# A change to a kernel

A Trainium2 kernel in raw Bass. Each change is traced through the code before it is run; then its result is given, and at the end why.

## The inputs

From the reference program:

~~~python
kernel_name = 'mk_decoder_preln_d1_seqx_r4_a85ea0'
~~~

The reference program's inputs, by name, type and shape:

~~~text
x: float32 [16, 128, 256]
ctx_1024: float32 [16, 128, 256]
L0_attn_Wq: float32 [256, 1024]
L0_attn_Wk: float32 [256, 1024]
L0_attn_Wv: float32 [256, 1024]
L0_attn_Wr: float32 [1024, 256]
L0_xattn_w_q: float32 [256, 1024]
L0_xattn_w_k: float32 [256, 1024]
L0_xattn_w_v: float32 [256, 1024]
L0_xattn_w_o: float32 [1024, 256]
L0_ffn_w_in: float32 [1024, 256]
L0_ffn_w_out: float32 [256, 512]
L0_ffn_w1: float32 [1024, 256]
L0_ffn_w2: float32 [8, 256, 512]
L0_ffn_wg: float32 [2, 256]
L0_ffn_we: float32 [8, 256]
L0_ffn_gb: float32 [2]
L0_ffn_eb: float32 [8]
~~~

## The kernel

This version passes the check below. Parts that the changes do not touch are left out, as marked.

~~~python
from contextlib import ExitStack
import concourse.bass as bass
from concourse import mybir
F32 = mybir.dt.float32
F32R = mybir.dt.float32r
ACT = mybir.ActivationFunctionType
ALU = mybir.AluOpType
AX = mybir.AxisListType
P = 128
B, S, D = 16, 128, 256
HEADS, HD = 16, 64
INNER = HEADS * HD
# ... lines 13 to 15 left out
NG = GROUPS + NE
# ... lines 17 to 21 left out
TPG = 4
GT = TPG * P
NGRP = B // TPG
KT = D // P
PAIRS = HEADS // 2
# ... lines 27 to 36 left out
BUFS = 3
HSLOTS = 12
def build(nc, x, ctxT, wq, wk, wv, wr, xq, xk, xv, xr, w1, win, wout, w2, wgate, bgate, out):
    ctx = ExitStack()
    with ctx:
# ... lines 42 to 49 left out
        ident = sb("ident", [P, P])
# ... lines 51 to 60 left out
        psS, psW, psT, psA = ps("psS"), ps("psW"), ps("psT"), ps("psA")
# ... lines 62 to 72 left out
        zT_mm, z_hi, z_lo = sem("zT_mm"), sem("z_hi"), sem("z_lo")
        qk_mm, q_copied, k_copied = sem("qk_mm"), sem("q_copied"), sem("k_copied")
        v_mm, v_copied = sem("v_mm"), sem("v_copied")
        s_seen = sem("s_seen")
        s_mm, min_done, exp_done, recip_done, prob_done = (
            sem("s_mm"), sem("min_done"), sem("exp_done"), sem("recip_done"), sem("prob_done"))
        pT_mm, pT0_copied, pT1_copied = sem("pT_mm"), sem("pT0_copied"), sem("pT1_copied")
        oT_mm, oT_hi, oT_lo = sem("oT_mm"), sem("oT_hi"), sem("oT_lo")
        proj_mm, res_done = sem("proj_mm"), sem("res_done")
        gate_mm, gate_biased, gate_T, gate_copied, gate_step, gate_exp = (
# ... lines 83 to 100 left out
        def flat(ap):
            return ap.rearrange("p a b -> p (a b)")
# ... lines 103 to 106 left out
        def product(o, lhs, rhs, start, stop, **kw):
            (lh, ll), (rh, rl) = lhs, rhs
            nc.tensor.matmul(o, lh, rl, start=start, stop=False, **kw)
            nc.tensor.matmul(o, lh, rh, start=False, stop=False, **kw)
            return nc.tensor.matmul(o, ll, rh, start=False, stop=stop, **kw)
        def ln_stats(dve, g, row_g, loaded=()):
            for t in range(TPG):
                if loaded:
                    dve.wait_ge(loaded[t], 16)
                nc.vector.bn_stats(bnst[:, t, :], row_tile(row_g, t)).then_inc(bn_done, 1)
            dve.wait_ge(bn_done, (g + 1) * TPG)
            dve.sem_inc(bn_seen, 1)
            for t in range(TPG):
                nc.vector.bn_aggr(mv[:, t, :], bnst[:, t, :]).then_inc(mv_done, 1)
        def ln_rows(dve, g, row_g):
            dve.wait_ge(rstd_done, g + 1)
            if not (isinstance(g, int) and g == 0):
                dve.wait_ge(zT_mm, g * KT)
            for t in range(TPG):
                nc.vector.tensor_scalar(z[:, t, :], row_tile(row_g, t), mv[:, t, 0:1], rstd[:, t:t + 1],
                                        ALU.subtract, ALU.mult).then_inc(z_done, 1)
# ... lines 128 to 132 left out
        def ln_rows_pool(pool, g, row_g, tiles):
            if 0 in tiles:
                pool.wait_ge(rstd_done, g + 1)
                pool.wait_ge(zT_mm, g * KT)
                pool.sem_inc(rstd_seen, 1)
            for t in tiles:
                nc.gpsimd.tensor_tensor(z[:, t, :], row_tile(row_g, t), mv[:, t, 0:1].broadcast_to([P, D]),
                                        ALU.subtract).then_inc(z_centred, 1)
            pool.wait_ge(z_centred, g * TPG + tiles[-1] + 1 - TPG)
# ... lines 142 to 163 stand in the diff
            for i in range(2):
                half = flat(xres[:, bass.ds((G - sub * NGRP) * TPG + 2 * i, 2), :])
                r = nc.vector.tensor_tensor(half, psA[:, i, :], half, ALU.add)
            r.then_inc(res_done, 1)
        L0 = 2 * NGRP
        ORDER = (1, 2, 0, 3)
        def gate_logits(pe, n, z_g, bank):
            pe.wait_ge(z_lo, (n + L0 + 1) * KT)
            for k in range(KT):
                mm = product(psW[0:NG, bank, :], (gws[0][:, k, :], gws[1][:, k, :]), (z_g[0][:, k, :], z_g[1][:, k, :]),
                             k == 0, k == KT - 1)
            mm.then_inc(gate_mm, 1)
        def gate_bias(act, n, dst, bank):
            act.wait_ge(gate_mm, n + 1)
            nc.scalar.activation(dst[0:NG, :], psW[0:NG, bank, :], ACT.Identity, bias=gbias[:, 0:1]).then_inc(gate_biased, 1)
        def gate_transposes(pe, n, src):
            pe.wait_ge(gate_biased, n + 1)
            for t in range(TPG):
                c = (ORDER[n] * TPG + t) * NG
                tr = nc.tensor.transpose(psW[:, 1, c:c + NG], src[0:NG, t * P:(t + 1) * P], ident[0:NG, 0:NG])
            tr.then_inc(gate_T, 1)
# ... lines 185 to 188 left out
        w1s = [sb(f"w1_{n}", [P, KT, 2 * HID], F32R) for n in ("hi", "lo")]
        graw = sb("graw", [P, KT, NG])
        gbias = sb("gbias", [NG, 1])
        gws = [sb(f"gw_{n}", [P, KT, NG], F32R) for n in ("hi", "lo")]
# ... lines 193 to 200 left out
        def wait_lo(eng, name):
            before = PIECES[:PIECES.index(name) + 1]
            by_pool = sum(n in BY_POOL for n in before)
            if name in BY_POOL:
                eng.wait_ge(w_lo_pool, by_pool)
            else:
                eng.wait_ge(w_lo, len(before) - by_pool)
# ... lines 208 to 216 left out
        def weights_lo(dve, n, dst, hi, scale=1.0):
            dve.wait_ge(w_hi, n + 1)
            nc.vector.scalar_tensor_tensor(dst, piece(n, dst.shape), scale, hi.bitcast(F32),
                                           ALU.mult, ALU.subtract).then_inc(w_lo, 1)
        def weights_lo_pool(pool, n, dst, hi):
            pool.wait_ge(w_hi, n + 1)
            nc.gpsimd.tensor_tensor(dst, piece(n, dst.shape), hi.bitcast(F32), ALU.subtract).then_inc(w_lo_pool, 1)
# ... lines 224 to 226 left out
        z_of = {1: z1, 2: z2, 0: (zhi, zlo)}
# ... lines 228 to 232 left out
        before = sb("before", [P, P], F32R)
# ... lines 234 to 244 left out
        with att:
            def ab(name, shape, dt=F32):
                return sb(name, shape, dt, att)
# ... lines 248 to 251 left out
            craw = stage[:, 2, CHUNK // 2:].rearrange("p (k t) -> p k t", k=KT)
            chi = ab("chi", [P, KT, GT], F32R)
            clo = ab("clo", [P, KT, GT], F32R)
            q = ab("q", [P, GT])
# ... lines 256 to 266 stand in the diff
            def columns(w, src, c, scale):
                return (k_rows(src)[:, :, c], wh[w][:, :, c], wl[w][:, :, c], scale)
# ... lines 269 to 278 left out
            pieces += [(k_rows(w1)[:, :, c], w1s[0][:, :, c], w1s[1][:, :, c], 1.0) for c in (lower, upper)]
            pieces += [(k_rows(win), wq_hi[:], wq_lo[:], 1.0)]
            late_sources = [k_rows(wout)]
# ... lines 282 to 292 stand in the diff
            def swaps(G, j):
                return [(PIECES.index(n), n in BY_POOL) for n in SWAPS.get((G, j), ())] if isinstance(G, int) else []
            block = att.enter_context(nc.Block())
            @block.sync
            def _(sp):
# ... lines 298 to 312 left out
                sp.dma_start(hs.rearrange("(t p) d -> p t d", p=P),
                             above[:].unsqueeze(1).broadcast_to([P, NT, HID])).then_inc(slots_zero, 16)
# ... lines 315 to 327 left out
            def _(pool):
                nc.gpsimd.memset(ident[:], 0.0).then_inc(zeroed, 1)
# ... lines 330 to 339 left out
                def step(G, j, after):
                    s = G * PAIRS + j
# ... lines 342 to 348 stand in the diff
                        pool.wait_ge(c_hi, G + 2 - NGRP)
                        nc.gpsimd.tensor_tensor(flat(clo[:]), flat(craw), flat(chi[:]).bitcast(F32),
                                                ALU.subtract).then_inc(c_lo, 1)
                    if j == LN_AT:
# ... lines 353 to 359 stand in the diff
                        ln_rows_pool(pool, G + 1, G + 1 - after * NGRP, range(t, t + 2))
                    for n, by_pool in swaps(G, j):
                        _, hi, lo, _ = pieces[n]
                        if by_pool:
                            weights_lo_pool(pool, n, lo, hi)
# ... lines 365 to 398 left out
            def _(act):
# ... lines 400 to 403 left out
                def split_context(cg):
                    act.wait_ge(ctx_in, (cg + 1) * 16)
                    nc.scalar.activation(flat(chi[:]), flat(craw), ACT.Copy).then_inc(c_hi, 1)
                def q_copy(G, j):
                    act.wait_ge(qk_mm, 2 * (G * PAIRS + j) + 1)
                    nc.scalar.activation(q[:], psW[:, Q, :], ACT.Copy).then_inc(q_copied, 1)
                def v_copy(G, half, t, bank):
# ... lines 411 to 453 stand in the diff
                        _, hi, _, scale = pieces[n]
                        weights_hi(act, n, hi, scale)
                    if isinstance(G, int) and (G, j) == GATE_AT:
                        act.wait_ge(gate_in, 32)
                        nc.scalar.activation(gws[0][:], graw[:], ACT.Copy).then_inc(g_hi, 1)
# ... lines 459 to 472 stand in the diff
                    for j in range(PEEL, PAIRS):
                        step(G, j, 0)
# ... lines 475 to 480 left out
                with act.Fori(NGRP, 2 * NGRP - 1) as G:
                    for j in range(PEEL, PAIRS):
                        step(G, j, 1)
                    for j in range(PEEL):
                        step(G + 1, j, 1)
# ... lines 486 to 515 stand in the diff
                            dve.sem_inc(s_seen, 1)
                            for n in range(TPG):
                                sc = psS[:, i, n * P:(n + 1) * P]
                                m = nc.vector.tensor_tensor_reduce(sc, sc, mask[:], 1.0, LARGE, ALU.add, ALU.min,
                                                                   nmin[:, i * TPG + n:i * TPG + n + 1])
                        else:
# ... lines 522 to 534 stand in the diff
                        ln_stats(dve, G + 1, row_g)
                    for i in range(2):
                        dve.wait_ge(exp_done, 2 * s + i + 1)
                        r = slice(i * TPG, (i + 1) * TPG)
# ... lines 539 to 557 stand in the diff
                            weights_lo(dve, n, lo, hi, scale)
                    if isinstance(G, int) and (G, j) == GATE_AT:
                        dve.wait_ge(g_hi, 1)
                        nc.vector.tensor_tensor(gws[1][:], graw[:], gws[0][:].bitcast(F32),
                                                ALU.subtract).then_inc(g_lo, 1)
                def first_lo(n):
                    weights_lo(dve, n, pieces[n][2], pieces[n][1], pieces[n][3])
                dve.sem_inc(res_done, 1)
# ... lines 566 to 575 stand in the diff
                for g in range(1, NGRP):
                    dve.wait_ge(x_in[g - 1], 16)
# ... lines 578 to 586 left out
                with dve.Fori(NGRP, 2 * NGRP - 1) as G:
                    for j in range(PEEL, PAIRS):
                        step(G, j, 1, causal=False)
                    for j in range(PEEL):
# ... lines 591 to 606 stand in the diff
                        g = G + j // PAIRS
# ... lines 608 to 628 stand in the diff
                    c = slice(half * HC, (half + 1) * HC)
                    r = slice(t * P, (t + 1) * P)
                    for k in range(KT):
# ... lines 632 to 645 stand in the diff
                    if not first:
                        pe.wait_ge(exp_done, 2 * s)
                    for b in range(TPG):
                        c = slice(b * P, (b + 1) * P)
                        for h, r in enumerate(head_rows):
                            mm = nc.tensor.matmul(psS[:, h, c], q[r, c], kt[r, c], start=True, stop=True,
# ... lines 652 to 734 stand in the diff
                    for j in range(PEEL, PAIRS):
                        step(0, G, j, 0)
# ... lines 737 to 742 left out
                with pe.Fori(NGRP, 2 * NGRP - 1) as G:
                    for j in range(PEEL, PAIRS):
                        step(1, G, j, 1)
                    for j in range(PEEL):
# ... lines 747 to 769 stand in the diff
            def fb(name, shape, dt=F32):
                return sb(name, shape, dt, ffn)
            wouts = hi_lo("wout", [P, HT, D], ffn)
# ... lines 773 to 775 left out
            zs = [z_of[0], z_of[1], z_of[2], z3]
# ... lines 777 to 819 left out
            Y_BANKS = [psT[:, 0, 0:D], psT[:, 1, 0:D], psW[:, 1, 0:D]]
# ... lines 821 to 833 left out
            ROUND = (range(0, 3 * TPG), range(3 * TPG, B))
# ... lines 835 to 885 left out
            def _(act):
# ... lines 887 to 894 left out
                def split(name):
# ... lines 896 to 899 left out
                    nc.scalar.activation(hids[0][:, m, :], silu[:, u % 2, :], ACT.Copy).then_inc(h_hi, 1)
                def w2_hi_part(i):
                    k, c = W2_PARTS[i]
                    act.wait_ge(w2_in[k], 16)
                    nc.scalar.activation(w2s[0][:, k, c], w2s[1][:, k, c].bitcast(F32), ACT.Copy).then_inc(w2_hi, 1)
                def exps(r):
                    tiles = slice(ROUND[r][0], ROUND[r][-1] + 1)
                    act.wait_ge(gate_step, r * GSTEPS + 4)
                    nc.scalar.activation(flat(probs[:, tiles, :]), flat(logits[:, tiles, :]), ACT.Exp).then_inc(gate_exp, 1)
                    act.preload_act_table(ACT.Silu)
# ... lines 910 to 916 stand in the diff
                unit(3)
                unit(4)
                act.preload_act_table(ACT.Exp)
# ... lines 920 to 936 left out
                def expert_hi(i):
# ... lines 938 to 940 left out
                    nc.scalar.activation(flat(hT(0, i)), T_BANKS[i % BUFS], ACT.Copy).then_inc(hT_hi, 1)
                def copy_rows(i):
# ... lines 943 to 945 left out
                    nc.scalar.activation(y_rows(i), Y_BANKS[i % BUFS], ACT.Copy).then_inc(y_copied, 1)
# ... lines 947 to 958 left out
            def _(dve):
# ... lines 960 to 969 left out
                def of_round(r):
                    tiles = slice(ROUND[r][0], ROUND[r][-1] + 1)
                    by_group = [t[:, tiles, GROUPS:NG].rearrange("p t (g e) -> p t g e", g=GROUPS) for t in (logits, probs)]
                    return tiles, logits[:, tiles, 0:GROUPS], by_group[0], probs[:, tiles, 0:GROUPS], by_group[1]
                def gate_maxima(r):
                    tiles, lg, le, _, _ = of_round(r)
# ... lines 976 to 981 left out
                def gate_ranks(r, between=None):
                    tiles, _, _, pg, pe4 = of_round(r)
# ... lines 984 to 1031 left out
                def logits_copy(r):
                    dve.wait_ge(gate_T, (NGRP - 1, NGRP)[r])
                    first, behind = ROUND[r][0], ROUND[r][-1] + 1
                    nc.vector.tensor_copy(flat(logits[:, first:behind, :]),
                                          psW[:, 1, first * NG:behind * NG]).then_inc(gate_copied, 1)
                def unit(u):
                    name = UNITS[u]
                    dve.wait_ge(silu_done, u + 1)
                    if name[0] == "H":
                        T = int(name[1:])
# ... lines 1042 to 1049 left out
                def split(name):
# ... lines 1051 to 1105 left out
                def add_shared(g):
# ... lines 1107 to 1110 left out
                    for i in range(2):
                        half = flat(xres[:, g * TPG + 2 * i:g * TPG + 2 * i + 2, :])
                        nc.vector.tensor_tensor(half, psA[:, i, :], half, ALU.add).then_inc(shared_added, 1)
                def add_routed(i):
                    T = OUT_ORDER[i]
# ... lines 1116 to 1125 left out
                dve.wait_ge(res_done, L0 + 1)
                ln_stats(dve, 3 + L0, 3)
                unit(0)
                logits_copy(0)
# ... lines 1130 to 1136 stand in the diff
                gate_ranks(0, between=3)
                logits_copy(1)
# ... lines 1139 to 1164 left out
                for i in range(NT):
                    dve.wait_ge(hT_hi, i + 1)
                    nc.vector.tensor_tensor(flat(hT(1, i)), T_BANKS[i % BUFS], flat(hT(0, i)).bitcast(F32),
                                            ALU.subtract).then_inc(hT_lo, 1)
# ... lines 1169 to 1186 left out
            def _(pe):
                def unit(name):
# ... lines 1189 to 1195 stand in the diff
                        pe.wait_ge(y_copied, NT)
                    if name[0] == "H":
                        T = int(name[1:])
                        for half in range(2):
                            for k in range(KT):
                                mm = token_half(pair, zs[T // TPG], T % TPG, half, k)
                    else:
# ... lines 1203 to 1205 left out
                        for half in range(2):
                            c = slice(half * HID + m * P, half * HID + (m + 1) * P)
                            for k in range(KT):
                                mm = product(pair[:, half, :], (wins[0][:, k, c], wins[1][:, k, c]),
                                             (zs[g][0][:, k, :], zs[g][1][:, k, :]), k == 0, k == KT - 1)
                    mm.then_inc(ab_mm, 1)
                def shared_out(g):
# ... lines 1213 to 1216 left out
                    else:
                        pe.wait_ge(res_done, L0 + 1)
                    for k in range(HT):
                        pe.wait_ge(h_lo, n * HT + k + 1)
                        for t in range(TPG):
                            r = slice(t * P, (t + 1) * P)
                            mm = product(psA[:, t // 2, (t % 2) * D:(t % 2 + 1) * D], (hids[0][:, k, r], hids[1][:, k, r]),
                                         (wouts[0][:, k, :], wouts[1][:, k, :]), k == 0 and t % 2 == 0, k == HT - 1,
                                         skip_group_check=True)
                    mm.then_inc(shared_mm, 1)
                def slot_counts():
# ... lines 1228 to 1230 left out
                    for t in range(B):
                        mm = nc.tensor.matmul(slots_ps[:, t + 1:B + 1, :], ones[:],
                                              sel[:, t, :].unsqueeze(1).broadcast_to([P, B - t, NE]), start=False,
                                              stop=t == B - 1, skip_group_check=True)
                    mm.then_inc(slot_mm, 1)
# ... lines 1236 to 1242 stand in the diff
                gate_transposes(pe, 3, logitsT)
                unit("H9")
# ... lines 1245 to 1262 left out
                def offset_of(i):
                    return pe.value_load(offsets[0:1, i:i + 1], min_val=0, max_val=(NE - 1) * D)
                def expert(i, offset):
                    pe.wait_ge(hT_lo, i + 1)
                    if i >= BUFS:
                        pe.wait_ge(y_copied, i - BUFS + 1)
                    for k in range(HT):
                        mm = product(Y_BANKS[i % BUFS], (hT(0, i)[:, k, :], hT(1, i)[:, k, :]),
                                     tuple(w[:, k, bass.ds(offset, D)] for w in w2s), k == 0, k == HT - 1)
                    mm.then_inc(y_mm, 1)
                pe.wait_ge(h_done, BEHIND)
                pe.wait_ge(experts_known, 1)
                pe.wait_ge(w2_lo, len(W2_PARTS))
# ... lines 1276 to 1285 stand in the diff
                        shared_out(0)
                    if name == "S20":
# ... lines 1288 to 1316 left out
~~~

## The check

Each version is built for the chip and then run in the instruction-level simulator with its race detector on. The run must end, and the outputs must be finite and agree with the reference within bounds. A version can fail by a data race, a semaphore race, a deadlock, NaN or inf, wrong values, a read of memory that it has not written, or a refusal by the build. The simulator fills memory that was never written with NaN and refuses most reads of bytes that still belong to an earlier tile.

## Change 1, to the kernel above

~~~diff
--- before.py
+++ after.py
@@ -142,22 +142,26 @@
             for t in tiles:
                 nc.gpsimd.tensor_tensor(z[:, t, :], z[:, t, :], rstd[:, t:t + 1].broadcast_to([P, D]),
                                         ALU.mult).then_inc(z_done, 1)
-        def z_transposes(pe, g, banks):
+        Z_MIXED = ((1, psT[:, 0, :]), (0, psW[:, 0, :]))
+        Z_FIRST = ((1, psW[:, 0, :]), (0, psT[:, 0, :]))
+        Z_IN_T = ((1, psT[:, 0, :]), (0, psT[:, 1, :]))
+        Z_IN_W = ((1, psW[:, 0, :]), (0, psW[:, 1, :]))
+        def z_transposes(pe, g, halves):
             pe.wait_ge(z_done, (g + 1) * TPG)
-            for k in range(KT):
+            for k, bank in halves:
                 for t in range(TPG):
-                    mm = nc.tensor.transpose(banks[:, k, t * P:(t + 1) * P], z[:, t, k * P:(k + 1) * P], ident[:])
+                    mm = nc.tensor.transpose(bank[:, t * P:(t + 1) * P], z[:, t, k * P:(k + 1) * P], ident[:])
                 mm.then_inc(zT_mm, 1)
-        def z_split_hi(act, g, banks, hi=None):
+        def z_split_hi(act, g, halves, hi=None):
             hi = zhi if hi is None else hi
-            for k in range(KT):
-                act.wait_ge(zT_mm, g * KT + k + 1)
-                nc.scalar.activation(hi[:, k, :], banks[:, k, :], ACT.Copy).then_inc(z_hi, 1)
-        def z_split_lo(dve, g, banks, split=None):
+            for n, (k, bank) in enumerate(halves):
+                act.wait_ge(zT_mm, g * KT + n + 1)
+                nc.scalar.activation(hi[:, k, :], bank, ACT.Copy).then_inc(z_hi, 1)
+        def z_split_lo(dve, g, halves, split=None):
             hi, lo = split or (zhi, zlo)
-            for k in range(KT):
-                dve.wait_ge(z_hi, g * KT + k + 1)
-                nc.vector.tensor_tensor(lo[:, k, :], banks[:, k, :], hi[:, k, :].bitcast(F32),
+            for n, (k, bank) in enumerate(halves):
+                dve.wait_ge(z_hi, g * KT + n + 1)
+                nc.vector.tensor_tensor(lo[:, k, :], bank, hi[:, k, :].bitcast(F32),
                                         ALU.subtract).then_inc(z_lo, 1)
         def residual(dve, G, sub):
             dve.wait_ge(proj_mm, (G + 1) * PAIRS)
@@ -256,11 +260,11 @@
             kt = ab("kt", [P, GT])
             v = ab("v", [P, TPG, INNER])
             nmin = ab("nmin", [P, TPG * 2])
-            prob = ab("prob", [P, TPG * 2, P])
+            prob = [ab(f"prob{n}", [P, TPG * 2, P]) for n in range(2)]
             psums = ab("psums", [P, TPG * 2])
             rsum = ab("rsum", [P, TPG * 2])
             pT = ab("pT", [P, 2, GT])
-            oT = [ab(f"oT_{n}", [P, 2, TPG, P], F32R) for n in ("hi", "lo")]
+            oT = [ab(f"oT_{n}", [P, TPG, P], F32R) for n in ("hi", "lo")]
             Q, K, V = 0, 1, 2
             HC, HP = INNER // 2, PAIRS // 2
             lower, upper = slice(0, HC), slice(HC, INNER)
@@ -282,11 +286,13 @@
             SWAPS = {(0, 0): ("wq upper", "wr lower"), (0, 1): ("wk upper",), (0, 2): ("wr upper",),
                      (NGRP - 1, 3): ("xq lower",), (NGRP - 1, 4): ("xk lower",), (NGRP - 1, 5): ("xv lower",),
                      (NGRP - 1, 7): ("xv upper",), (NGRP, 0): ("xr lower", "xq upper"), (NGRP, 1): ("xk upper",),
-                     (NGRP, 2): ("xr upper",), (2 * NGRP - 1, 3): ("w1 lower",), (2 * NGRP - 1, 5): ("w1 upper",)}
+                     (NGRP, 3): ("xr upper",), (2 * NGRP - 1, 3): ("w1 lower",), (2 * NGRP - 1, 5): ("w1 upper",)}
             assert len(pieces) == PIECES.index("wout")
             STEPS = 2 * NGRP * PAIRS
             PEEL = 3
             LN_AT = PEEL
+            V_AT = 2
+            ZT_AT = PAIRS - 2
             GATE_AT = (2 * NGRP - 1, 4)
             N_CONST = 4
             head_rows = [slice(h * HD, (h + 1) * HD) for h in range(2)]
@@ -342,7 +348,7 @@
                     for i in range(2):
                         pool.wait_ge(recip_done, 2 * s + i + 1)
                         r = slice(i * TPG, (i + 1) * TPG)
-                        nc.gpsimd.tensor_tensor(prob[:, r, :], prob[:, r, :],
+                        nc.gpsimd.tensor_tensor(prob[j % 2][:, r, :], prob[j % 2][:, r, :],
                                                 rsum[:, r].unsqueeze(2).broadcast_to([P, TPG, P]),
                                                 ALU.mult).then_inc(prob_done, 1)
                     if j == PAIRS - 2 and after == 1:
@@ -353,7 +359,7 @@
                         ln_scale(pool, G + 1)
                     if after == 2 and j == LN_AT + 1:
                         ln_scale(pool, L0 + 1)
-                    if after == 2 and j == PAIRS - 2:
+                    if after == 2 and j == PAIRS - 1:
                         ln_scale(pool, L0 + 2)
                     if after < 2 and j in (LN_AT + 1, LN_AT + 2):
                         t = (j - LN_AT - 1) * 2
@@ -411,43 +417,45 @@
                     act.wait_ge(v_mm, G * 2 * TPG + half * TPG + t + 1)
                     nc.scalar.activation(v[:, t, half * HC:(half + 1) * HC], psW[:, bank, :], ACT.Copy).then_inc(v_copied, 1)
                 def pT_copy(s):
-                    act.wait_ge(pT_mm, 2 * s - 1)
+                    act.wait_ge(pT_mm, 2 * s + 1)
                     nc.scalar.activation(pT[:, 0, :], psT[:, 0, :], ACT.Copy).then_inc(pT0_copied, 1)
-                def oT_split(s, parity):
-                    act.wait_ge(oT_mm, s)
-                    nc.scalar.activation(flat(oT[0][:, parity, :, :]), psT[:, 1, :], ACT.Copy).then_inc(oT_hi, 1)
-                def step(G, j, after, depth=2):
+                def oT_split(s):
+                    act.wait_ge(oT_mm, s + 1)
+                    nc.scalar.activation(flat(oT[0][:]), psW[:, 1, :], ACT.Copy).then_inc(oT_hi, 1)
+                def step(G, j, after, depth=3):
                     s = G * PAIRS + j
+                    if depth > 2:
+                        oT_split(s - 3)
                     if depth > 1:
-                        oT_split(s - 1, j % 2)
-                    if depth > 0:
-                        pT_copy(s)
+                        pT_copy(s - 2)
                     for i in range(2):
                         act.wait_ge(min_done, 2 * s + i + 1)
-                        if depth > 0:
-                            act.wait_ge(pT_mm, 2 * s + i - 1)
+                        if i == 0 and depth > 1:
+                            act.wait_ge(pT_mm, 2 * (s - 1))
                         for n in range(i * TPG, (i + 1) * TPG):
-                            e = nc.scalar.activation(prob[:, n, :], flat(psS[:])[:, n * P:(n + 1) * P], ACT.Exp,
+                            e = nc.scalar.activation(prob[j % 2][:, n, :], flat(psS[:])[:, n * P:(n + 1) * P], ACT.Exp,
                                                      bias=nmin[:, n:n + 1], scale=-1.0, accum_out=psums[:, n:n + 1])
                         e.then_inc(exp_done, 1)
                         if i == 0 and (j + 1 < PAIRS or after < 2):
                             q_copy(G, j + 1)
                         elif i == 0:
                             gate_bias(act, 0, q, 0)
-                            gate_bias(act, 1, kt, 1)
                     if j == PAIRS - 2 and after == 1:
                         act.wait_ge(qk_mm, 2 * (s + 2))
                         split_context(G + 1 - NGRP)
-                    if 1 <= j <= TPG:
-                        v_copy(G, 1, j - 1, 0)
-                    if after < 2 and j == PAIRS - 2:
-                        z_split_hi(act, G + 1, psW)
-                    if after == 2 and j >= PAIRS - 3:
-                        n = j - (PAIRS - 3)
-                        z_split_hi(act, L0 + n, psW, z_of[ORDER[n]][0])
+                    if depth < 2:
+                        for t in (2 * j, 2 * j + 1):
+                            v_copy(0, 0, t, (t + 1) % 2)
+                    if V_AT <= j < V_AT + TPG:
+                        v_copy(G, 1, j - V_AT, 0)
+                    if after < 2 and j == ZT_AT:
+                        z_split_hi(act, G + 1, Z_MIXED)
+                    if after == 2 and j >= ZT_AT:
+                        n = j - ZT_AT
+                        z_split_hi(act, L0 + n, (Z_MIXED, Z_IN_T)[n], z_of[ORDER[n]][0])
                     if j == PAIRS - 1 and after < 2:
                         for t in range(TPG):
-                            v_copy(G + 1, 0, t, t % 2)
+                            v_copy(G + 1, 0, t, (t + 1) % 2)
                     for n, _ in swaps(G, j):
                         if n == N_ATT - 1:
                             act.wait_ge(proj_mm, NGRP * PAIRS)
@@ -459,14 +467,11 @@
                 def first_hi(n):
                     weights_hi(act, n, pieces[n][1], pieces[n][3])
                 first_hi(Q)
-                z_split_hi(act, 0, psW)
+                z_split_hi(act, 0, Z_FIRST)
                 first_hi(K)
+                q_copy(0, 0)
                 first_hi(V)
-                q_copy(0, 0)
-                for t in range(TPG):
-                    v_copy(0, 0, t, t % 2)
-                    if t == 0:
-                        first_hi(3)
+                first_hi(3)
                 for j in range(PEEL):
                     step(0, j, 0, depth=j)
                 with act.Fori(0, NGRP - 1) as G:
@@ -486,30 +491,34 @@
                 for j in range(PEEL, PAIRS):
                     step(2 * NGRP - 1, j, 2)
                 act.preload_act_table(ACT.Silu)
-                oT_split(STEPS - 1, 0)
-                pT_copy(STEPS)
+                oT_split(STEPS - 3)
+                pT_copy(STEPS - 2)
+                gate_bias(act, 1, kt, 0)
+                oT_split(STEPS - 2)
+                pT_copy(STEPS - 1)
                 act.wait_ge(qk_mm, 2 * STEPS)
                 weights_hi(act, N_ATT + 2, wq_hi[:])
+                oT_split(STEPS - 1)
+                z_split_hi(act, L0 + 2, Z_IN_T, z_of[ORDER[2]][0])
                 gate_bias(act, 2, logitsT, 0)
-                oT_split(STEPS, 1)
             @block.vector
             def _(dve):
                 def k_copy(G, j):
                     dve.wait_ge(qk_mm, 2 * (G * PAIRS + j) + 2)
                     nc.vector.tensor_copy(kt[:], psW[:, K, :]).then_inc(k_copied, 1)
                 def pT_copy(s):
-                    dve.wait_ge(pT_mm, 2 * s)
+                    dve.wait_ge(pT_mm, 2 * s + 2)
                     nc.vector.tensor_copy(pT[:, 1, :], psT[:, 1, :]).then_inc(pT1_copied, 1)
-                def oT_split(s, parity):
-                    dve.wait_ge(oT_hi, s)
-                    nc.vector.tensor_tensor(flat(oT[1][:, parity, :, :]), psT[:, 1, :],
-                                            flat(oT[0][:, parity, :, :]).bitcast(F32), ALU.subtract).then_inc(oT_lo, 1)
-                def step(G, j, after, causal=True, depth=2, sub=0):
+                def oT_split(s):
+                    dve.wait_ge(oT_hi, s + 1)
+                    nc.vector.tensor_tensor(flat(oT[1][:]), psW[:, 1, :], flat(oT[0][:]).bitcast(F32),
+                                            ALU.subtract).then_inc(oT_lo, 1)
+                def step(G, j, after, causal=True, depth=3, sub=0):
                     s = G * PAIRS + j
                     row_g = G + 1 - after * NGRP
+                    if depth > 2:
+                        oT_split(s - 3)
                     for i in range(2):
-                        if i and depth > 1:
-                            oT_split(s - 1, j % 2)
                         dve.wait_ge(s_mm, 2 * s + i + 1)
                         r = slice(i * TPG, (i + 1) * TPG)
                         if causal:
@@ -522,13 +531,14 @@
                             m = nc.vector.tensor_reduce(nmin[:, r], psS[:, i, :].rearrange("p (n k) -> p n k", k=P),
                                                         AX.X, ALU.min)
                         m.then_inc(min_done, 1)
-                    if after == 2 and j >= LN_AT:
-                        n = {LN_AT: 0, LN_AT + 1: 1, PAIRS - 2: 2, PAIRS - 1: 3}.get(j, 0)
-                        if j > LN_AT and n:
-                            ln_rows(dve, L0 + n - 1, ORDER[n - 1])
+                    if depth > 1:
+                        pT_copy(s - 2)
+                    if after == 2:
+                        if j == LN_AT + 1:
+                            ln_rows(dve, L0, ORDER[0])
                         if j == LN_AT:
-                            dve.wait_ge(res_done, NGRP + ORDER[n] + 2)
-                            ln_stats(dve, L0 + n, ORDER[n])
+                            dve.wait_ge(res_done, NGRP + ORDER[0] + 2)
+                            ln_stats(dve, L0, ORDER[0])
                     elif j == LN_AT:
                         if after:
                             dve.wait_ge(res_done, (G + 2 - NGRP if isinstance(G, int) else NGRP) + 1)
@@ -539,19 +549,20 @@
                         nc.vector.reciprocal(rsum[:, r], psums[:, r]).then_inc(recip_done, 1)
                         if i == 0 and (j + 1 < PAIRS or after < 2):
                             k_copy(G, j + 1)
-                        if i == 0 and depth > 0:
-                            pT_copy(s)
-                    if after == 2 and j in (LN_AT + 1, PAIRS - 2):
-                        n = 1 if j == LN_AT + 1 else 2
-                        dve.wait_ge(res_done, NGRP + ORDER[n] + 2)
-                        ln_stats(dve, L0 + n, ORDER[n])
-                    if j == 1 and not (isinstance(G, int) and G == 0):
+                    if after == 2 and j == LN_AT + 1:
+                        dve.wait_ge(res_done, NGRP + ORDER[1] + 2)
+                        ln_stats(dve, L0 + 1, ORDER[1])
+                    if j == 2 and not (isinstance(G, int) and G == 0):
                         residual(dve, G - 1, sub)
-                    if after < 2 and j == PAIRS - 2:
-                        z_split_lo(dve, G + 1, psW)
-                    if after == 2 and j >= PAIRS - 3:
-                        n = j - (PAIRS - 3)
-                        z_split_lo(dve, L0 + n, psW, z_of[ORDER[n]])
+                    if after < 2 and j == ZT_AT:
+                        z_split_lo(dve, G + 1, Z_MIXED)
+                    if after == 2 and j >= ZT_AT:
+                        n = j - ZT_AT
+                        z_split_lo(dve, L0 + n, (Z_MIXED, Z_IN_T)[n], z_of[ORDER[n]])
+                        ln_rows(dve, L0 + n + 1, ORDER[n + 1])
+                        if n == 0:
+                            dve.wait_ge(res_done, NGRP + ORDER[2] + 2)
+                            ln_stats(dve, L0 + 2, ORDER[2])
                     for n, by_pool in swaps(G, j):
                         _, hi, lo, scale = pieces[n]
                         if not by_pool:
@@ -566,10 +577,10 @@
                 ln_stats(dve, 0, 0, x_first)
                 ln_rows(dve, 0, 0)
                 first_lo(Q)
-                z_split_lo(dve, 0, psW)
+                z_split_lo(dve, 0, Z_FIRST)
                 first_lo(K)
+                k_copy(0, 0)
                 first_lo(V)
-                k_copy(0, 0)
                 first_lo(3)
                 for j in range(PEEL):
                     step(0, j, 0, depth=j)
@@ -591,16 +602,19 @@
                         step(G + 1, j, 1, causal=False, sub=1)
                 for j in range(PEEL, PAIRS):
                     step(2 * NGRP - 1, j, 2, causal=False)
-                oT_split(STEPS - 1, 0)
-                pT_copy(STEPS)
+                oT_split(STEPS - 3)
+                pT_copy(STEPS - 2)
+                oT_split(STEPS - 2)
+                pT_copy(STEPS - 1)
                 weights_lo(dve, N_ATT + 2, wq_lo[:], wq_hi[:])
-                oT_split(STEPS, 1)
+                oT_split(STEPS - 1)
+                z_split_lo(dve, L0 + 2, Z_IN_T, z_of[ORDER[2]])
             @block.tensor
             def _(pe):
                 pe.wait_ge(consts, N_CONST)
                 for _ in range(WARM):
                     nc.tensor.matmul(psA[:, 0, 0:P], ident[:], ident[:], start=True, stop=True)
-                def qk_project(sub, G, j):
+                def qk_project(sub, G, j, v_behind=None, evacuated=None):
                     jj = j % PAIRS
                     sources = [(zhi, zlo), (chi, clo) if sub == 1 else (zhi, zlo)]
                     if jj == 0:
@@ -608,21 +622,21 @@
                     half = "lower" if jj < HP else "upper"
                     if jj % HP == 0:
                         wait_lo(pe, f"{'wx'[sub]}q {half}")
-                    if j == 1:
-                        pe.wait_ge(v_copied, G * 2 * TPG + TPG)
-                    elif 3 <= j <= TPG + 2:
-                        pe.wait_ge(v_copied, G * 2 * TPG + TPG + j - 2)
+                    if v_behind is not None:
+                        pe.wait_ge(v_copied, v_behind)
                     for n, (hi, lo) in enumerate(sources):
                         if n == K and jj % HP == 0:
                             wait_lo(pe, f"{'wx'[sub]}k {half}")
                             if sub == 1 and jj == 0:
                                 pe.wait_ge(c_lo, g + 1 - NGRP)
-                        for k in range(KT):
+                        if n == K and evacuated is not None:
+                            pe.wait_ge(oT_lo, evacuated)
+                        for i, k in enumerate((1, 0)):
                             if n == Q and jj == 0:
-                                pe.wait_ge(z_lo, g * KT + k + 1)
+                                pe.wait_ge(z_lo, g * KT + (KT if evacuated is not None else i + 1))
                             c = slice(jj * P, (jj + 1) * P)
                             mm = product(psW[:, n, :], (wh[n][:, k, c], wl[n][:, k, c]), (hi[:, k, :], lo[:, k, :]),
-                                         k == 0, k == KT - 1)
+                                         i == 0, i == KT - 1)
                         mm.then_inc(qk_mm, 1)
                 def v_project(sub, half, t, bank):
                     hi, lo = (chi, clo) if sub == 1 else (zhi, zlo)
@@ -632,14 +646,14 @@
                         mm = product(psW[:, bank, :], (hi[:, k, r], lo[:, k, r]), (wh[V][:, k, c], wl[V][:, k, c]),
                                      k == 0, k == KT - 1)
                     mm.then_inc(v_mm, 1)
-                def v_first_half(sub, G):
+                def v_first_half(sub, G, s, tiles=range(TPG)):
                     wait_lo(pe, f"{'wx'[sub]}v lower")
-                    for t in range(TPG):
-                        if t < 2:
-                            pe.wait_ge((q_copied, k_copied)[t], G * PAIRS + 1)
+                    for n, t in enumerate(tiles):
+                        if n < 2:
+                            pe.wait_ge((k_copied, q_copied)[n], s + 2)
                         else:
                             pe.wait_ge(v_copied, G * 2 * TPG + t - 1)
-                        v_project(sub, 0, t, t % 2)
+                        v_project(sub, 0, t, (t + 1) % 2)
                 def scores(s, first=False):
                     pe.wait_ge(q_copied, s + 1)
                     pe.wait_ge(k_copied, s + 1)
@@ -652,83 +666,87 @@
                                                   skip_group_check=True)
                             if b == TPG - 1:
                                 mm.then_inc(s_mm, 1)
-                def p_transposes(s, i, first=False):
-                    pe.wait_ge(prob_done, 2 * s + i - 1)
-                    if not first and i == 1:
-                        pe.wait_ge(oT_lo, s - 1)
-                    for n in range(TPG):
-                        mm = nc.tensor.transpose(psT[:, i, n * P:(n + 1) * P], prob[:, i * TPG + n, :], ident[:])
-                    mm.then_inc(pT_mm, 1)
+                def p_transposes(s, j):
+                    for i in range(2):
+                        for n in range(TPG):
+                            mm = nc.tensor.transpose(psT[:, i, n * P:(n + 1) * P], prob[j % 2][:, i * TPG + n, :], ident[:])
+                        mm.then_inc(pT_mm, 1)
                 def weighted_values(s, j):
-                    pe.wait_ge(pT0_copied, s)
-                    pe.wait_ge(pT1_copied, s)
+                    pe.wait_ge(pT0_copied, s + 1)
+                    pe.wait_ge(pT1_copied, s + 1)
                     for b in range(TPG):
                         keys = slice(b * P, (b + 1) * P)
                         for h, r in enumerate(head_rows):
                             c = slice(j * P + h * HD, j * P + (h + 1) * HD)
-                            mm = nc.tensor.matmul(psT[r, 1, keys], v[:, b, c], pT[:, h, keys], start=True, stop=True,
-                                                  skip_group_check=True)
+                            mm = nc.tensor.matmul(psW[r, 1, keys], v[:, b, c], pT[:, h, keys],
+                                                  start=True, stop=True, skip_group_check=True)
                     mm.then_inc(oT_mm, 1)
-                def out_project(j, parity):
+                def out_project(j):
                     for t in range(TPG):
-                        mm = product(psA[:, t // 2, (t % 2) * D:(t % 2 + 1) * D], tuple(o[:, parity, t, :] for o in oT),
+                        mm = product(psA[:, t // 2, (t % 2) * D:(t % 2 + 1) * D], tuple(o[:, t, :] for o in oT),
                                      (wo_hi[:, j, :], wo_lo[:, j, :]), j == 0 and t % 2 == 0, j == PAIRS - 1,
                                      skip_group_check=True)
                     mm.then_inc(proj_mm, 1)
-                def step(sub, G, j, after, depth=2):
+                def step(sub, G, j, after, depth=3):
                     s = G * PAIRS + j
+                    if depth > 1:
+                        pe.wait_ge(prob_done, 2 * (s - 1))
+                        if j == PAIRS - 1:
+                            pe.wait_ge(z_lo, (L0 if after == 2 else G + 1) * KT + 1)
                     scores(s, first=depth == 0)
-                    if depth > 0:
-                        p_transposes(s, 0)
-                    if j + 1 < PAIRS:
-                        if after == 2 and j == PAIRS - 2:
-                            pe.wait_ge(z_lo, (L0 + 1) * KT)
-                        qk_project(sub, G, j + 1)
-                    elif after < 2:
-                        qk_project(after, G, j + 1)
+                    if depth > 1:
+                        p_transposes(s - 2, j)
+                    evacuated = s - 2 if depth > 2 else None
+                    if j + 1 < PAIRS or after < 2:
+                        v_behind = None
+                        if depth == 1:
+                            v_behind = 2
+                        elif j == 0 and depth or depth == 2:
+                            v_behind = G * 2 * TPG + TPG
+                        elif V_AT < j <= V_AT + TPG:
+                            v_behind = G * 2 * TPG + TPG + j - V_AT
+                        qk_project(sub if j + 1 < PAIRS else after, G, j + 1, v_behind, evacuated)
                     else:
                         pe.wait_ge(gate_in, 32)
                         pe.wait_ge(g_lo, 1)
-                        pe.wait_ge(z_lo, (L0 + 2) * KT)
-                        for n in range(2):
-                            gate_logits(pe, n, z_of[ORDER[n]], n)
-                    if depth > 0:
-                        p_transposes(s, 1, first=depth == 1)
+                        gate_logits(pe, 0, z_of[ORDER[0]], 0)
+                    if j == ZT_AT:
+                        pe.wait_ge(q_copied, s + 2)
+                        pe.wait_ge(pT0_copied, s - 1)
+                        z_transposes(pe, L0 if after == 2 else G + 1, Z_MIXED)
+                    elif after == 2 and j == PAIRS - 1:
+                        pe.wait_ge(pT0_copied, s - 1)
+                        pe.wait_ge(pT1_copied, s - 1)
+                        z_transposes(pe, L0 + 1, Z_IN_T)
+                    if depth > 2:
+                        if j == 3:
+                            pe.wait_ge(res_done, G + 1)
+                            wait_lo(pe, f"{'wx'[sub]}r lower")
+                        if j == HP + 3:
+                            wait_lo(pe, f"{'wx'[sub]}r upper")
+                        pe.wait_ge(oT_lo, s - 2)
+                        out_project((j - 3) % PAIRS)
+                    if depth < 2:
+                        v_first_half(0, 0, s, (2 * j, 2 * j + 1))
+                    if V_AT <= j < V_AT + TPG:
+                        pe.wait_ge(q_copied, s + 2)
+                        if j == V_AT:
+                            wait_lo(pe, f"{'wx'[sub]}v upper")
+                        v_project(sub, 1, j - V_AT, 0)
+                    if j == PAIRS - 1 and after < 2:
+                        v_first_half(after, G + 1, s)
                     if depth > 1:
                         if j == 2:
-                            pe.wait_ge(res_done, G + 1)
-                            wait_lo(pe, f"{'wx'[sub]}r lower")
+                            pe.wait_ge(v_copied, G * 2 * TPG + TPG)
                         if j == HP + 2:
-                            wait_lo(pe, f"{'wx'[sub]}r upper")
-                        if after < 2 or j < PAIRS - 1:
-                            out_project((j - 2) % PAIRS, j % 2)
-                    if 1 <= j <= TPG:
-                        pe.wait_ge(q_copied, s + 2)
-                        if j == 1:
-                            wait_lo(pe, f"{'wx'[sub]}v upper")
-                        v_project(sub, 1, j - 1, 0)
-                    if j == PAIRS - 2 or after == 2 and j == PAIRS - 3:
-                        pe.wait_ge(q_copied, s + 2)
-                        pe.wait_ge(k_copied, s + 2)
-                    if after < 2 and j == PAIRS - 2:
-                        z_transposes(pe, G + 1, psW)
-                    if after == 2 and j >= PAIRS - 3:
-                        if j == PAIRS - 1:
-                            pe.wait_ge(gate_biased, 2)
-                        z_transposes(pe, L0 + j - (PAIRS - 3), psW)
-                    if j == PAIRS - 1 and after < 2:
-                        v_first_half(after, G + 1)
-                    if depth > 0:
-                        if j == 1:
-                            pe.wait_ge(v_copied, G * 2 * TPG + TPG)
-                        if j == HP + 1:
                             pe.wait_ge(v_copied, G * 2 * TPG + 2 * TPG)
-                        weighted_values(s, (j - 1) % PAIRS)
-                    if after == 2 and j == PAIRS - 1:
-                        out_project(j - 2, j % 2)
-                z_transposes(pe, 0, psW)
+                        if j + 1 < PAIRS:
+                            pe.wait_ge(k_copied, s + 2)
+                        elif after < 2:
+                            pe.wait_ge(v_copied, (G + 1) * 2 * TPG + TPG - 1)
+                        weighted_values(s - 2, (j - 2) % PAIRS)
+                z_transposes(pe, 0, Z_FIRST)
                 qk_project(0, 0, 0)
-                v_first_half(0, 0)
                 for j in range(PEEL):
                     step(0, 0, j, 0, depth=j)
                 with pe.Fori(0, NGRP - 1) as G:
@@ -747,23 +765,34 @@
                         step(1, G + 1, j, 1)
                 for j in range(PEEL, PAIRS):
                     step(1, 2 * NGRP - 1, j, 2)
-                p_transposes(STEPS, 0)
-                p_transposes(STEPS, 1)
-                out_project(PAIRS - 2, 0)
-                gate_logits(pe, 2, z_of[ORDER[2]], 0)
-                gate_transposes(pe, 0, q)
-                gate_transposes(pe, 1, kt)
+                pe.wait_ge(z_lo, (L0 + 2) * KT)
+                pe.wait_ge(prob_done, 2 * (STEPS - 1))
+                p_transposes(STEPS - 2, 0)
+                pe.wait_ge(gate_biased, 1)
+                gate_logits(pe, 1, z_of[ORDER[1]], 0)
+                pe.wait_ge(oT_lo, STEPS - 2)
+                out_project(PAIRS - 3)
+                weighted_values(STEPS - 2, PAIRS - 2)
+                pe.wait_ge(prob_done, 2 * STEPS)
+                p_transposes(STEPS - 1, 1)
                 wait_lo(pe, "w1 lower")
                 wait_lo(pe, "w1 upper")
                 pe.wait_ge(exp_done, 2 * STEPS)
                 for k in range(KT):
                     token_half(psS, z_of[ORDER[0]], 0, 0, k)
-                weighted_values(STEPS, PAIRS - 1)
+                pe.wait_ge(oT_lo, STEPS - 1)
+                out_project(PAIRS - 2)
+                weighted_values(STEPS - 1, PAIRS - 1)
+                z_transposes(pe, L0 + 2, Z_IN_T)
                 for k in range(KT):
                     mm = token_half(psS, z_of[ORDER[0]], 0, 1, k)
                 mm.then_inc(ab_mm, 1)
                 pe.wait_ge(oT_lo, STEPS)
-                out_project(PAIRS - 1, 1)
+                out_project(PAIRS - 1)
+                pe.wait_ge(gate_biased, 2)
+                gate_logits(pe, 2, z_of[ORDER[2]], 0)
+                gate_transposes(pe, 0, q)
+                gate_transposes(pe, 1, kt)
                 gate_transposes(pe, 2, logitsT)
         ffn = ExitStack()
         with ffn:
@@ -910,7 +939,7 @@
                 unit(0)
                 unit(1)
                 unit(2)
-                z_split_hi(act, 3 + L0, psW, zs[3][0])
+                z_split_hi(act, 3 + L0, Z_IN_W, zs[3][0])
                 act.preload_act_table(ACT.Exp)
                 exps(0)
                 gate_bias(act, 3, logitsT, 0)
@@ -1130,7 +1159,7 @@
                 ln_rows(dve, 3 + L0, 3)
                 unit(1)
                 unit(2)
-                z_split_lo(dve, 3 + L0, psW, zs[3])
+                z_split_lo(dve, 3 + L0, Z_IN_W, zs[3])
                 dve.wait_ge(gate_copied, 1)
                 dve.wait_ge(ffn_consts, 4)
                 gate_maxima(0)
@@ -1189,7 +1218,7 @@
                     u = UNITS.index(name)
                     pair = ABS[u % 2]
                     if u == 1:
-                        pe.wait_ge(oT_lo, STEPS)
+                        pe.wait_ge(z_lo, (L0 + 3) * KT)
                     if u >= 2:
                         pe.wait_ge(h_done, u - 1)
                     if u >= BEHIND:
@@ -1236,7 +1265,7 @@
                 unit("H5")
                 unit("H6")
                 pe.wait_ge(gate_copied, 1)
-                z_transposes(pe, L0 + 3, psW)
+                z_transposes(pe, L0 + 3, Z_IN_W)
                 unit("H7")
                 gate_logits(pe, 3, zs[3], 0)
                 unit("H8")
@@ -1276,10 +1305,9 @@
                 turn(0)
                 turn(1)
                 for i in range(NT):
-                    offset = offset_of(i)
                     if i + 2 < NT:
                         turn(i + 2)
-                    expert(i, offset)
+                    expert(i, offset_of(i))
                 for name in UNITS[BEHIND:]:
                     unit(name)
                     if name == "S10":
~~~

### Trace

1. Hunks in order.
   - z helpers take (k, bank) lists: Z_MIXED, Z_FIRST, Z_IN_T, Z_IN_W over psT and psW. Semaphores zT_mm, z_hi, z_lo.
   - `prob` becomes two buffers; `oT` loses its parity dimension. `rsum`, `psums`, `nmin` stay single.
   - SWAPS: "xr upper" moves from (NGRP, 2) to (NGRP, 3). V_AT = 2 and ZT_AT = 6 are new.
   - Pool: `prob[j % 2]`; one `ln_scale` moves to j = 7.
   - ACT: `pT_copy(s - 2)`, `oT_split(s - 3)` from psW bank 1, exp into `prob[j % 2]`, moved V copies and z splits, new prologue and tail.
   - DVE: the same shift, residual at j = 2, new LN order, new tail.
   - PE: qk_project with `v_behind`/`evacuated` and k order (1, 0); p_transposes two steps behind; weighted_values into psW bank 1; out_project three behind; new tail.
   - FFN: Z_IN_W for group 3, a z_lo wait in unit 1, and `offset_of` moved next to `expert`.

2. Space: `prob` grows by 8*128*4 = 4096 B per partition. `oT` goes from 2*(2*4*128*4) = 8192 B to 4096 B. The net change is 0.

3. Z order at the start. Z_FIRST puts k=1 in psW bank 0 and k=0 in psT bank 0. Its first write into psW bank 0 follows the evacuation of that bank, and the K write into psW bank 1 follows z_lo 2. Closed by `pe.wait_ge(z_lo, g * KT + (KT if evacuated is not None else i + 1))`.

4. psW bank 1 in a middle step, s = 12. weighted_values(9) was written at step 11. Step 12 writes K only after `pe.wait_ge(oT_lo, evacuated)` with evacuated = 10, which counts oT 0..9. weighted_values(10) then waits k_copied 14, so K of step 13 is out. At j = 7 it waits v_copied (G+1)*8+3, covering V tile 2 in bank 1; tile 3 is in bank 0. Closed.

5. psT. p_transposes(s-2) overwrites banks read by pT_copy(s-3). PE waited pT0_copied and pT1_copied s-2 in the previous weighted_values. At j = 6, Z_MIXED writes psT bank 0 after `pT0_copied, s - 1`, and step 7 waits z_lo (G+1)*KT+1 before its transposes. Closed.

6. V prologue. Step 0 writes tiles 0 and 1 after k_copied 2 and q_copied 2; step 1 waits v_copied 2; step 2 waits 4. ACT copies from bank (t+1)%2, as PE writes. Closed. For `v`, the lower half is rewritten at j = 7, when pairs 0 to 3 are finished (pair 3 at j = 5). The upper half is rewritten from j = 2, after pair 7 was used at j = 1.

7. `prob` reuse. Does exp(s) overwrite `prob[j % 2]` before PE has read step s-2? `act.wait_ge(pT_mm, 2 * (s - 1))` stands before exp i = 0 and counts both halves of steps 0..s-2. For s = 0 and 1 the buffers are fresh. Closed. The single `oT` is written after oT_mm s-2, which PE raises behind out_project(s-4). Closed.

8. `rsum` remains one buffer, though the pipeline is deeper. DVE writes it with `nc.vector.reciprocal(rsum[:, r], psums[:, r])` after `dve.wait_ge(exp_done, 2 * s + i + 1)`. Pool reads it in `rsum[:, r].unsqueeze(2)` after `recip_done, 2 * s + i + 1`. What keeps DVE's write in step s behind Pool's read in step s-1?
   - Before the change, exp(s, i) waited pT_mm 2s+i-1. The transposes behind it waited prob_done 2s+i-1, so Pool's half i of step s-1 had ended. That chain ordered the two.
   - Now exp(s) waits pT_mm 2(s-1). The transposes behind that wait prob_done 2(s-1), which covers Pool steps 0..s-2 only.

9. By hand at s = 1 (depth 1). PE issues scores(1) after q_copied 2, k_copied 2 and exp_done 2, with no prob_done wait since `if depth > 1` is false. DVE takes minima and raises min_done 3. ACT skips the pT_mm wait and raises exp_done 3. DVE then writes rsum[:, 0:4]. Pool's read of rsum[:, 0:4] for step 0 waits only recip_done 1 and signals prob_done 1, which nobody on that chain has waited for. At s = 12 PE waits prob_done 22, while Pool's step 11 raises 23 and 24. The gap is in every step. The engines run unsynchronised except through semaphores (the Trainium skill's Architecture page), so a likely time distance is no order.

10. Can another link close it? Pool's other signals inside a step, such as z_centred, z_done, c_lo and w_lo_pool, belong to LN, context and weight pieces at certain j. The first V halves wait k_copied, q_copied and v_copied, none of which Pool raises. The recip loop's printed lines have no prob_done wait. A write-after-read race on rsum stands from step 1.

11. `psums` and `nmin`: exp(s) writes psums after min_done of step s, which DVE raises behind its reciprocals of step s-1. nmin is rewritten after exp_done of step s-1. Neither has the Pool gap.

12. SWAPS (NGRP, 3). `swaps` returns a list only `if isinstance(G, int)`. With PEEL = 3, step (NGRP, 3) is the first trip of `with act.Fori(NGRP, 2 * NGRP - 1) as G: for j in range(PEEL, PAIRS)`, where G is a loop value. The same holds on DVE. So "xr upper" is never split. At j = HP+3 = 7 of group 4, PE executes `wait_lo(pe, "xr upper")`, whose count cannot be reached: the next piece, "w1 lower", stands at (7, 3). This would hang, but only at s = 39, far behind s = 1.

13. out_project and residual. Pair 7 is projected at j = 2, residual waits proj_mm G*8 in that step, and PE waits res_done G+1 at j = 3. "xr lower" at (NGRP, 0) follows oT_mm of the j = 7 step, behind out_project of pair 3 at j = 6. Closed.

14. Tail. z_transposes(L0+2, Z_IN_T) follows weighted_values(STEPS-1), which waited for both pT copies. gate_logits(1) follows gate_biased 1. These close, but the run is not expected to get there.

15. Two faults stand. The rsum race between DVE and Pool is present from step 1 and in every step. The missing "xr upper" swap stops PE in group 4. The race is met first with a detector that goes by ordering, so a data race is forecast; the hang is the alternative if that access pair goes unreported.

Verdict before the run: it fails with a data race (chance of passing: 3 in 100).

### Result

The version failed with a data race.

~~~text
RaceCondition: Single-core race (core 0)
WRITE(rsum) without proper synchronization with prior op READ(rsum) which is Pool instruction #15, but this WRITE is only synchronized with Pool instructions through #14.
Prior Instruction I-128 :  PL TensorTensor wait:S[recip_done]>=1 out=[dt.float32@prob0_set:[[1024, 128], [1, 512]]] in=[dt.float32@prob0_set:[[1024, 128], [1, 512]], dt.float32@rsum_set:[[8, 128], [1, 4], [0, 128]]] op=AluOpType.mult  update:S[prob_done]++1
Current Instruction I-1622 : DVE Reciprocal wait:S[exp_done]>=3 out=[dt.float32@rsum_set:[[8, 128], [1, 4]]] in=[dt.float32@psums_set:[[8, 128], [1, 4]]]  update:S[recip_done]++1
~~~

## Trying a fix

Steps 8 and 9 found it: DVE I-1622 waits exp_done 3, while Pool #15 (I-128) still reads `rsum`. DVE must wait for prob_done 2s+i-1; this needs no space. Step 12's missing "xr upper" must return to integer step (NGRP, 2), behind the proj_mm wait likely guarding it.

~~~diff
--- before.py
+++ after.py
@@ -287,5 +287,5 @@
                      (NGRP - 1, 3): ("xq lower",), (NGRP - 1, 4): ("xk lower",), (NGRP - 1, 5): ("xv lower",),
                      (NGRP - 1, 7): ("xv upper",), (NGRP, 0): ("xr lower", "xq upper"), (NGRP, 1): ("xk upper",),
-                     (NGRP, 3): ("xr upper",), (2 * NGRP - 1, 3): ("w1 lower",), (2 * NGRP - 1, 5): ("w1 upper",)}
+                     (NGRP, 2): ("xr upper",), (2 * NGRP - 1, 3): ("w1 lower",), (2 * NGRP - 1, 5): ("w1 upper",)}
             assert len(pieces) == PIECES.index("wout")
             STEPS = 2 * NGRP * PAIRS
@@ -547,4 +547,6 @@
                         dve.wait_ge(exp_done, 2 * s + i + 1)
                         r = slice(i * TPG, (i + 1) * TPG)
+                        if depth > 0:
+                            dve.wait_ge(prob_done, 2 * s + i - 1)
                         nc.vector.reciprocal(rsum[:, r], psums[:, r]).then_inc(recip_done, 1)
                         if i == 0 and (j + 1 < PAIRS or after < 2):
~~~

Each reciprocal now follows Pool's read of the same `rsum` half one step earlier, which needs only that step's recip_done, so no cycle arises. At (NGRP, 2) PE projects pair 7 before its V tile, so proj_mm reaches 32 without later ACT work. No space is added. The remaining risk is a second fault in left-out lines or in the new tail, which the first race hid. Chance of passing: 66 in 100.

The patched version passed the check.

The pass confirms the added order; the patched version was not run on a chip. It cures the race, and DVE gives up overlapping a reciprocal with Pool's previous multiply of that half. The same wait before ACT's exp would also serve. "needs only that step's recip_done" is false: Pool's earlier waits, such as `c_hi` and `z_centred`, stand first. The `proj_mm` guard was guessed from left-out `N_ATT`. No run tested the table line alone.

## Why change 1 failed

A rewrite must be ordered behind the last read. The race detector enforces this, and the Trainium skill's architecture page says that engines synchronise only through semaphores. Before the change, the `pT_mm` wait in front of each exp carried the order, since the transposes behind it followed Pool's multiply. A chip would be harmed if Pool lagged: it would scale step s-1 with the reciprocals of step s.

The trace in hindsight. The forecast was right, and steps 8 and 9 decided it.

Step 9's "The gap is in every step" is too wide, and step 15 repeats it. At s = 0 there is no earlier read, so the gap starts at s = 1. Other links close it at a few later places, which step 10 missed. At j = 7 before a context group, DVE's second reciprocal stands behind `k_copy`, whose K product waits `c_lo`, and Pool raises `c_lo` after both multiplies of j = 6.

Step 12's hang was not run. Its printed basis is sound: `isinstance(G, int)` fails for (NGRP, 3) inside `Fori`, and the wait falls at s = 4*8 + 7 = 39. The exact count rests on the left-out `PIECES` and `BY_POOL`. The patched version puts "xr upper" back at (NGRP, 2). Its pass also supports the points closed in steps 3 to 7, 11, 13 and 14 as far as the simulator goes.

To carry over. When a pipeline between engines is made one step deeper and one buffer is doubled for it, recount the waits for every other buffer whose reuse the old waits ordered, here the `rsum` that DVE writes and Pool reads beside `prob`. When a table is looked up only for integer indices, as in `swaps`, and an entry is moved to another step, check that this step is still unrolled with an integer index.
